# A change to a kernel

A Trainium2 kernel in raw Bass. Each change is traced through the code before it is run; then its result is given, and at the end why.

## The inputs

From the reference program:

~~~python
kernel_name = 'mk_adj_preln_d2_adj_r2_819f32'
~~~

The reference program's inputs, by name, type and shape:

~~~text
x: float32 [3327, 256]
adj: float32 [3327, 3327]
L0_gnn_W1: float32 [256, 64]
L0_gnn_W2: float32 [64, 64]
L0_gnn_W3: float32 [256, 64]
L0_gnn_U1: float32 [2, 256, 256]
L0_gnn_U2: float32 [2, 256, 256]
L0_gnn_U3: float32 [2, 256, 256]
L0_gnn_gamma: float32 [256]
L0_gnn_beta: float32 [256]
L1_gnn_weight: float32 [256, 256]
L1_gnn_bias: float32 [256]
L1_gnn_node_w: float32 [256, 1]
L1_gnn_edge_w: float32 [256, 256]
~~~

## The kernel

This version passes the check below. Parts that the changes do not touch are left out, as marked.

~~~python
from contextlib import ExitStack
import numpy as np
import concourse.bass as bass
from concourse import mybir
ALU = mybir.AluOpType
ACT = mybir.ActivationFunctionType
F32 = mybir.dt.float32
F16 = mybir.dt.float16
BF16 = mybir.dt.bfloat16
I8 = mybir.dt.int8
AX = mybir.AxisListType
P = 128
N = 3327
NT = -(-N // P)
NPAD = NT * P
D = 256
DA = 64
KC = D // P
HALF = NT // 2
CH = 512
NCH = -(-N // CH)
NPAIR = NT // 2
GRP = 4
NGRP = -(-NT // GRP)
EPS = 1e-5
P_NUC = 0.9
NEG_BIG = -9000000000000000.0
BISECT = 19
LOG_STEP = 8.0
LEAST = 0.9 * (1 - P_NUC) / N
HROW = D + 1 + NT
TRIPLES = -(-NT // 3)
BEATS = 2 * BISECT + 2
LAST = TRIPLES - 1
FIRST_PART = 10
APART = 14
HALVES = 8 * NT // LAST
MARGIN = 2.0 ** -19
PIECES = (0, 7, 14, 20, 26)
NPIECE = len(PIECES) - 1
class Own:
    def __init__(self, eng, sem):
        self.eng, self.sem, self.base, self.n = eng, sem, 0, 0
    def start(self, base):
        self.base, self.n = base, 0
    def link(self, ins):
        self.n += 1
        ins.then_inc(self.sem, 1)
        self.eng.wait_ge(self.sem, self.base + self.n)
def chunk_width(c):
    return min(CH, N - c * CH)
def group_blocks(q):
    return range(GRP * q, min(GRP * q + GRP, NT))
def program(nc, x, adjT, adjR, W1T, W2, W3, U1, U2, U3, gamma, beta, weight, bias, node_w, edge_w, ident_in, out):
    with ExitStack() as ctx:
        def scratch(name, shape):
            return nc.dram_tensor(name, shape, F32, kind="Internal").ap()
# ... lines 58 to 63 left out
        psum = [ctx.enter_context(nc.psum_tensor(f"bank{b}", [P, CH], F32)) for b in range(8)]
        def sb_in(stack):
            return lambda name, shape, dt: stack.enter_context(nc.sbuf_tensor(name, shape, dt))
        def sem_in(stack):
            held = []
            def sem(name):
                held.append(stack.enter_context(nc.semaphore(name)))
                return held[-1]
            def cleared():
                with nc.Block() as block:
                    @block.gpsimd
                    def _(pool):
                        for s in held:
                            pool.sem_clear(s)
            return sem, cleared
        sb = sb_in(ctx)
        ident = sb("ident", [P, P], F32)
        rinv = sb("rinv", [P, NT], F32)
        cinv = sb("cinv", [P, NT], F32)
        csum = sb("csum", [P, NT], F32)
        with ExitStack() as l0:
            sb0 = sb_in(l0)
            later = [sb0(n, [P, NPAD], F16) for n in ("qs1", "kh1", "kl1")]
            with ExitStack() as s0:
                sbs = sb_in(s0)
                qs, kh2, kl2 = (sbs(n, [P, NPAD], F16) for n in ("qs0", "kh0", "kl0"))
                wq2 = sbs("wq2", [P, KC, P], F32)
                wk2 = sbs("wk2", [P, KC, P], F32)
                hb = sbs("hb", [P, NT, HROW], F32)
                phase_h(nc, sem_in, psum, sb_in, locals())
                layer_step(nc, sem_in, psum, sb_in, 0, (qs, kh2, kl2), hb, hb, locals())
            with ExitStack() as s1:
                sbs = sb_in(s1)
                x2 = sbs("x2", [P, NT, 2 * D], F32)
                xab = sbs("xab", [P, NT, D], F32)
                layer_step(nc, sem_in, psum, sb_in, 1, later, x2, xab, locals())
        with ExitStack() as l1:
            sb1 = sb_in(l1)
            hth = sb1("hth", [P, KC, NPAD], F16)
            htl = sb1("htl", [P, KC, NPAD], F16)
            sup = sb1("sup", [P, NT, 2 * D], F16)
            natt_in = sb1("natt_in", [P, NT], F32)
            adj = sb1("e_adj", [P, 3, NPAD], F32)
            adj_in = [l1.enter_context(nc.semaphore(f"e_adj_in{i}")) for i in range(3)]
            phase_mid(nc, sem_in, psum, sb_in, locals())
            phase_edges(nc, sem_in, psum, sb_in, locals())
def phase_h(nc, sem_in, psum, sb_in, env):
    x, W1T, W2, W3, ident_in = env["x"], env["W1T"], env["W2"], env["W3"], env["ident_in"]
    ident, hb = env["ident"], env["hb"]
    qs, kh2, kl2, wq2, wk2 = (env[n] for n in ("qs", "kh2", "kl2", "wq2", "wk2"))
    BATCH = (0, 2, 6, 10, 14, 18, 22, 26)
    NB = len(BATCH) - 1
    psW, psX, psK = psum[0], psum[1:4], psum[4:8]
    with ExitStack() as c:
# ... lines 118 to 128 left out
        S = {n: sem("h_" + n) for n in (
# ... lines 130 to 135 left out
            def load(i):
                tiles = slice(BATCH[i], BATCH[i + 1])
                sp.dma_start(xs[:, tiles, :], x[:, tiles, :]).then_inc(x_in[i], 16)
# ... lines 139 to 149 left out
        def _(pool):
# ... lines 151 to 164 left out
            def keep(t):
                pool.wait_ge(S["q_high"], t + 1)
                nc.gpsimd.tensor_copy(qs[0:DA, t * P:(t + 1) * P], q16[0:DA, t % 4, :]).then_inc(S["q_kept"], 1)
            own.link(nc.gpsimd.memset(power[:], -0.5))
            for i in range(NB + 2):
# ... lines 170 to 175 left out
        def _(dve):
            own = Own(dve, S["own_dve"])
            def statistics(i):
                dve.wait_ge(x_in[i], 16)
                for t in range(BATCH[i], BATCH[i + 1]):
                    own.link(nc.vector.bn_stats(stat[:, t], xs[:, t]))
                for t in range(BATCH[i], BATCH[i + 1]):
                    nc.vector.bn_aggr(mv[:, t], stat[:, t]).then_inc(S["moments"], 1)
            def low_parts(t):
                cols = slice(t * P, (t + 1) * P)
                dve.wait_ge(S["k_high"], t + 1)
                dve.wait_ge(S["q_high"], t + 1)
                nc.vector.tensor_tensor(kl2[:, cols], psK[t % 4][:, 0:P], kh2[:, cols], ALU.subtract)
                nc.vector.tensor_tensor(qs[DA:P, cols], psK[t % 4][DA:P, P:2 * P], q16[DA:P, t % 4, :], ALU.subtract).then_inc(S["qk_low"], 1)
            statistics(0)
            statistics(1)
# ... lines 192 to 199 left out
        def _(act):
            def positive(t):
                batch = next(i for i in range(NB) if BATCH[i + 1] > t)
                act.wait_ge(S["roots_ready"], batch + 1)
                nc.scalar.activation(hb[:, t, 0:D], xs[:, t], ACT.Relu, scale=inv[:, t:t + 1], bias=nmr[:, t:t + 1]).then_inc(S["h_ready"], 1)
            def columns(t):
                act.wait_ge(S["xt_done"], t + 1)
                if t >= 2:
                    act.wait_ge(S["qk_done"], t - 1)
                nc.scalar.activation(xT[:, t % 2], psX[t % 3][:, 0:D].rearrange("p (c n) -> p c n", c=KC), ACT.Copy).then_inc(S["xt_ready"], 1)
            def high_parts(t):
                act.wait_ge(S["qk_done"], t + 1)
                nc.scalar.activation(kh2[:, t * P:(t + 1) * P], psK[t % 4][:, 0:P], ACT.Copy).then_inc(S["k_high"], 1)
                if t >= 4:
                    act.wait_ge(S["qk_low"], t - 3)
                    act.wait_ge(S["q_kept"], t - 3)
                nc.scalar.activation(q16[:, t % 4, :], psK[t % 4][:, P:2 * P], ACT.Copy).then_inc(S["q_high"], 1)
            act.wait_ge(S["w12_done"], 1)
            for half in range(2):
# ... lines 219 to 228 left out
        def _(pe):
            def turn(t):
                pe.wait_ge(S["h_ready"], t + 1)
                if t >= 3:
                    pe.wait_ge(S["xt_ready"], t - 2)
                for k in range(KC):
                    last = nc.tensor.transpose(psX[t % 3][:, k * P:(k + 1) * P], hb[:, t, k * P:(k + 1) * P], ident[:])
                last.then_inc(S["xt_done"], 1)
            def project(t):
                pe.wait_ge(S["xt_ready"], t + 1)
                if t >= 4:
                    pe.wait_ge(S["qk_low"], t - 3)
                for n, w in enumerate((wk2, wq2)):
                    for k in range(KC):
                        last = nc.tensor.matmul(psK[t % 4][:, n * P:(n + 1) * P], w[:, k, :], xT[:, t % 2, k, :], start=(k == 0), stop=(k == KC - 1))
                last.then_inc(S["qk_done"], 1)
            pe.wait_ge(S["w12_in"], 32)
            for k in range(KC):
# ... lines 247 to 257 left out
def due(b, start, stop, count):
    def before(x):
        return min(max(x - start, 0), stop - start) * count // (stop - start)
    return range(before(b), before(b + 1))
def roles(g):
    return [r for r in (0, 1, 2) if 3 * g + r < NT]
def load_order(g):
    return [r for r in ((1, 0) if g == LAST else (2, 0, 1)) if r in roles(g)]
def home(g, r):
    return 3 * (g % 2) + (2 - r if g == LAST else (r + g // 2) % 3)
def rate(it):
    if it + 1 < BISECT:
        up = 2.0 ** (LOG_STEP / 2 ** (it + 1))
        return up, 1.0 / up
    return 1.0 - MARGIN, 2.0 ** (-LOG_STEP / 2 ** it) * (1.0 - MARGIN)
def layer_step(nc, sem_in, psum, sb_in, s, qk, s_op, a_op, env):
# ... lines 274 to 277 left out
    SW = D * (s + 1)
    SN = SW + (1 - s)
    SX = NT if s == 0 else 0
    tag = f"s{s}_"
    NSLAB = 2 if s else 3
    RSX, RXA = (1, 2) if s else (6, 3)
    TURN, STRIDE = 21, 5
    psL, psT, psA, psS = psum[0:2], psum[2:4], psum[4:6], psum[6:8]
    LOADS = [(g, r) for g in range(TRIPLES) for r in load_order(g)]
    DONE = [(g, r) for g in range(TRIPLES) for r in roles(g)]
    USES = []
    ITEMS = ("turn", "su", "zu", "qk") if s == 0 else ()
# ... lines 290 to 295 left out
    PLACE = {use: v for v, use in enumerate(USES)}
    def sweeps(g, b):
        return [HALVES * g + h for h in due(b, 12 if s == 1 and g == 0 else 3, BEATS - 1, HALVES)] if g < LAST else []
    SWEPT = {}
    for g in range(LAST):
        for b in range(BEATS):
            for h in sweeps(g, b):
                if h % (2 * NPIECE) == 2 * NPIECE - 1:
                    beat = (g, b + 3) if b + 3 < 2 * BISECT else (g + 1, b + 3 - 2 * BISECT)
                    SWEPT.setdefault(beat, []).append(h // (2 * NPIECE))
    with ExitStack() as c:
# ... lines 307 to 312 left out
        wT = sb(tag + "wT", [P, 2, CH], F32)
        sx_out = sb(tag + "sx_out", [P, RSX, SW], F32)
        xa_out = sb(tag + "xa_out", [P, RXA, D], F32)
        mx = sb(tag + "mx", [P, 6, NCH], F32)
        nb, Z, target, mid, hit, mass, kept, rk = (
            sb(tag + n, [P, 6], F32) for n in ("nb", "Z", "target", "mid", "hit", "mass", "kept", "rk"))
        cnt, gap, base, over, sgn, fac, mean = (sb(tag + n, [P, 1], F32) for n in ("cnt", "gap", "base", "over", "sgn", "fac", "mean"))
        u12 = sb(tag + "u12", [P, KC, 2 * D], F32)
        S = {n: sem(tag + n) for n in (
            "lg_done", "lg_free", "nb_ready", "exp_done", "w_ready", "rk_ready", "tr_done", "ev_done", "ax_done",
            "acc_free", "slab_used", "sa_free", "rows_zero", "a_eval", "a_begun", "a_base", "a_over", "a_sgn", "a_fac", "a_mid",
            "weights")}
        if s == 0:
            strip = sb("strip", [P, 2, 7 * P], F32)
            strip_in = [sem(f"strip_in{i}") for i in range(2)]
            parts = sb("parts", [P, NT, 1 + NT], F32)
            u3 = sb("s0_u3", [P, KC, 2 * D], F32)
            xT = sb("s0_xT", [P, 2 * KC, P], F32)
            su_out = sb("s0_su_out", [P, 2 * D], F32)
            zu_out = sb("s0_zu_out", [P, 2 * D], F32)
            q16 = sb("s0_q16", [P, P], F16)
            wq2, wk2 = env["wq2"], env["wk2"]
            qs1, kh1, kl1 = env["later"]
            S.update({n: sem(tag + n) for n in (
                "col_done", "csum_done", "rsum_ready", "rinv_ready", "turned", "xt_ready", "xt_stored", "su_done", "su_taken", "su_stored",
                "zu_done", "zu_taken", "zu_stored", "qk_done", "k_high", "q_high", "qk_low", "q_kept")})
        else:
            xT = sb("s1_xT", [P, 2, D], F32)
            xt_in = [sem(f"s1_xt_in{i}") for i in range(2)]
            x2_in = [sem(f"s1_x2_in{i}") for i in range(NPIECE)]
            S.update({n: sem(tag + n) for n in ("xab_in", "sx_stored", "c_own", "cinv_ready", "x2_ready")})
            xa_stored = [sem(f"{tag}xa_stored{i}") for i in range(2)]
        slab_in = [sem(f"{tag}slab_in{i}") for i in range(NSLAB)]
        mass_done = [sem(f"{tag}mass{r}") for r in range(2)]
        begun, mid_ready, hit_ready = ([sem(f"{tag}{n}{r}") for r in range(2)] for n in ("begun", "mid", "hit"))
        def st(t, g, r):
            k = 3 * (g % 2) + r
            return t[:, k:k + 1]
        def row(g, r):
            return rows[:, home(g, r), 0:N]
        def w2d(ap):
            return ap.rearrange("(c p) n -> p c n", p=P)
        def bank_of(kind, i):
            return psT[PLACE[kind, i] % 2]
        c.callback(cleared)
        block = c.enter_context(nc.Block())
        @block.sync
        def _(sp):
            def strips(i):
                t, p = divmod(i, NPIECE)
                n = PIECES[p + 1] - PIECES[p]
                if i >= NSLAB:
                    sp.wait_ge(S["slab_used"], i - NSLAB + 1)
                sp.dma_start(slab[:, i % NSLAB, 0:n, :], adjT[t, :, PIECES[p]:PIECES[p + 1], :]).then_inc(slab_in[i % NSLAB], 16)
                if s == 0:
                    if i >= 2:
                        sp.wait_ge(S["slab_used"], i - 1)
                    sp.dma_start(strip[:, i % 2, 0:n * P], adjR[t, :, PIECES[p] * P:PIECES[p + 1] * P]).then_inc(strip_in[i % 2], 16)
                elif p == 0:
                    if t >= 2:
                        sp.wait_ge(S["slab_used"], NPIECE * (t - 1))
                    sp.dma_start(xT[:, t % 2], sxT_d[t]).then_inc(xt_in[t % 2], 16)
            if s == 1:
                for p in range(NPIECE):
                    tiles = slice(PIECES[p], PIECES[p + 1])
                    sp.dma_start(s_op[:, tiles, :], su_d[tiles].rearrange("t p d -> p t d")).then_inc(x2_in[p], 16)
            for i in range(NSLAB):
                strips(i)
            sp.dma_start(u12[:, :, 0:D], w2d(U1[1 - s])).then_inc(S["weights"], 16)
            sp.dma_start(u12[:, :, D:2 * D], w2d(U2[1 - s])).then_inc(S["weights"], 16)
            if s == 0:
                for k in range(2):
                    sp.dma_start(u3[:, :, k * D:(k + 1) * D], w2d(U3[k])).then_inc(S["weights"], 16)
            else:
                sp.dma_start(a_op[:], zu_d[:, :, D:2 * D].rearrange("t p d -> p t d")).then_inc(S["xab_in"], 16)
            for i in range(NSLAB, NPIECE * NT):
                strips(i)
        @block.gpsimd
        def _(pool):
            if s == 0:
                for t in range(NT):
                    pool.wait_ge(S["q_high"], t + 1)
                    nc.gpsimd.tensor_copy(qs1[0:DA, t * P:(t + 1) * P], q16[0:DA, :]).then_inc(S["q_kept"], 1)
        @block.scalar
        def _(act):
            def exponent(l):
                g, r = LOADS[l]
                act.wait_ge(S["nb_ready"], l + 1)
                nc.scalar.activation(row(g, r), row(g, r), ACT.Exp, bias=st(nb, g, r),
                                     accum_out=st(Z, g, r)).then_inc(S["exp_done"], 1)
            def begin(g, r):
                act.wait_ge(S["exp_done"], LOADS.index((g, r)) + 1)
                nc.scalar.activation(st(target, g, 2), st(Z, g, r), ACT.Copy, scale=2.0 * P_NUC).then_inc(S["a_begun"], 1)
                nc.scalar.activation(st(mid, g, 2), st(Z, g, r), ACT.Copy, scale=-LEAST * 2.0 ** LOG_STEP).then_inc(S["a_begun"], 1)
                act.wait_ge(S["a_begun"], 2 * (g + 1))
            def sides(g, it):
                up, down = rate(it)
                last = -1.0 if it + 1 == BISECT else 1.0
                nc.scalar.activation(base[:], st(mid, g, 2), ACT.Identity, scale=float(N), bias=st(target, g, 2)).then_inc(S["a_base"], 1)
                nc.scalar.activation(fac[:], st(mid, g, 2), ACT.Copy, scale=last * (down - up) / 2).then_inc(S["a_fac"], 1)
                nc.scalar.activation(mean[:], st(mid, g, 2), ACT.Copy, scale=last * (down + up) / 2).then_inc(S["a_fac"], 1)
            def above(g, n):
                act.wait_ge(S["a_base"], n + 1)
                act.wait_ge(S["a_eval"], 2 * n + 1)
                nc.scalar.activation(over[:], cnt[:], ACT.Identity, scale=st(mid, g, 2), bias=base[:]).then_inc(S["a_over"], 1)
            def settle(g, n):
                act.wait_ge(S["a_over"], n + 1)
                act.wait_ge(S["a_eval"], 2 * n + 2)
                nc.scalar.activation(sgn[:], gap[:], ACT.Sign, scale=-2.0, bias=over[:]).then_inc(S["a_sgn"], 1)
                act.wait_ge(S["a_sgn"], n + 1)
                act.wait_ge(S["a_fac"], 2 * n + 2)
                nc.scalar.activation(st(mid, g, 2), sgn[:], ACT.Identity, scale=fac[:], bias=mean[:]).then_inc(S["a_mid"], 1)
                act.wait_ge(S["a_mid"], n + 1)
            def evacuate(n):
                w = P * len(group_blocks(n % NGRP))
                act.wait_ge(S["tr_done"], n + 1)
                if n >= 2:
                    act.wait_ge(S["ax_done"], n - 1)
                nc.scalar.activation(wT[:, n % 2, 0:w], bank_of("quad", n)[:, 0:w], ACT.Copy).then_inc(S["ev_done"], 1)
            def attended(f):
                act.wait_ge(S["ax_done"], NGRP * (f + 1))
                act.wait_ge(S["rk_ready"], f + 1)
                if s == 0 and f >= RXA:
                    act.wait_ge(S["turned"], f - RXA + 1)
                if s == 1 and f >= RXA:
                    act.wait_ge(xa_stored[f % 2], 16 * (f // 2))
                nc.scalar.activation(xa_out[:, f % RXA], psA[f % 2][:, 0:D], ACT.Copy, scale=rk[:, f % 6:f % 6 + 1]).then_inc(S["acc_free"], 1)
                if s == 1:
                    act.wait_ge(S["acc_free"], f + 1)
                    act.dma_start(xa_d[f], xa_out[:, f % 2]).then_inc(xa_stored[f % 2], 16)
            def swept(t):
                act.wait_ge(S["slab_used"], NPIECE * (t + 1))
                if s == 0 and t >= RSX:
                    act.wait_ge(S["turned"], t - RSX + 1)
                if s == 1 and t >= 1:
                    act.wait_ge(S["sx_stored"], 16 * t)
                if s == 0:
                    nc.scalar.activation(parts[:, t, :], psS[t % 2][:, D:SN + NT], ACT.Copy).then_inc(S["col_done"], 1)
                nc.scalar.activation(sx_out[:, t % RSX], psS[t % 2][:, 0:SW], ACT.Copy).then_inc(S["sa_free"], 1)
                if s == 1:
                    act.wait_ge(S["sa_free"], t + 1)
                    act.dma_start(sx_d[t], sx_out[:, 0]).then_inc(S["sx_stored"], 16)
            def columns(t):
                act.wait_ge(S["turned"], t + 1)
                if t >= 1:
                    act.wait_ge(S["qk_done"], t)
                    act.wait_ge(S["xt_stored"], 16 * t)
                nc.scalar.activation(xT[:], bank_of("turn", t).rearrange("p (c n) -> p c n", n=P), ACT.Copy).then_inc(S["xt_ready"], 1)
            def send_columns(t):
                act.wait_ge(S["xt_ready"], t + 1)
                act.dma_start(sxT_d[t], flat(xT[:, 0:KC, :])).then_inc(S["xt_stored"], 16)
            def mixed(t):
                act.wait_ge(S["su_done"], t + 1)
                act.wait_ge(S["rinv_ready"], t // 3 + 1)
                if t >= 1:
                    act.wait_ge(S["su_stored"], 16 * t)
                nc.scalar.activation(su_out[:, 0:D], bank_of("su", t)[:, 0:D], ACT.Copy, scale=rinv[:, t:t + 1]).then_inc(S["su_taken"], 1)
                nc.scalar.activation(su_out[:, D:2 * D], bank_of("su", t)[:, D:2 * D], ACT.Copy).then_inc(S["su_taken"], 1)
            def send_mixed(t):
                act.wait_ge(S["su_taken"], 2 * (t + 1))
                act.dma_start(su_d[t], su_out[:]).then_inc(S["su_stored"], 16)
            def mixed_attended(t):
                act.wait_ge(S["zu_done"], t + 1)
                if t >= 1:
                    act.wait_ge(S["zu_stored"], 16 * t)
                nc.scalar.activation(zu_out[:], bank_of("zu", t)[:], ACT.Copy).then_inc(S["zu_taken"], 1)
            def send_attended(t):
                act.wait_ge(S["zu_taken"], t + 1)
                act.dma_start(zu_d[t], zu_out[:]).then_inc(S["zu_stored"], 16)
            def high_parts(t):
                act.wait_ge(S["qk_done"], t + 1)
                nc.scalar.activation(kh1[:, t * P:(t + 1) * P], bank_of("qk", t)[:, 0:P], ACT.Copy).then_inc(S["k_high"], 1)
                if t >= 1:
                    act.wait_ge(S["qk_low"], t)
                    act.wait_ge(S["q_kept"], t)
                nc.scalar.activation(q16[:], bank_of("qk", t)[:, P:2 * P], ACT.Copy).then_inc(S["q_high"], 1)
            def item(t, after):
                if after == 1:
# ... lines 491 to 501 left out
            def beats(g, h):
                if g == LAST:
                    return (2 * h, 2 * h + 1) if h <= NGRP + 3 else (h + NGRP + 4,)
                return (h,)
# ... lines 506 to 522 left out
            def fill_end(r, b):
                t = 3 * LAST + r
                for q in due(b, 1, 1 + NGRP, NGRP):
                    evacuate(NGRP * t + q)
                if b == 9:
                    attended(t)
                if s == 0:
                    item(t, b - 9)
            act.wait_ge(S["rows_zero"], 1)
            for l in range(3):
                exponent(l)
            for g in range(TRIPLES):
                r, rounds = (1, FIRST_PART) if g == LAST else (2, BISECT)
                begin(g, r)
                for it in range(rounds):
                    n = BISECT * g + it
                    nc.scalar.activation(adump[:], row(g, r), ACT.Sign, bias=st(mid, g, 2), accum_out=cnt[:]).then_inc(S["a_eval"], 1)
                    sides(g, it)
                    for b in beats(g, 2 * it):
                        fill(g, b)
                    above(g, n)
                    act.wait_ge(S["a_eval"], 2 * n + 1)
                    nc.scalar.activation(adump[:], row(g, r), ACT.Relu, bias=st(mid, g, 2), accum_out=gap[:]).then_inc(S["a_eval"], 1)
                    for b in beats(g, 2 * it + 1):
                        fill(g, b)
                    settle(g, n)
            for b in range(2 * FIRST_PART + NGRP + 4, 2 * BISECT):
                fill(LAST, b)
            for r in roles(LAST):
                for b in range(APART + 1):
                    fill_end(r, b)
            if s == 0:
                for n in ("xt_stored", "su_stored", "zu_stored"):
                    act.wait_ge(S[n], 16 * NT)
            else:
                act.wait_ge(S["sx_stored"], 16 * NT)
                for i in range(2):
                    act.wait_ge(xa_stored[i], 16 * (NT // 2))
        @block.vector
        def _(dve):
            def take(n):
                l, ch = divmod(n, NCH)
                g, r = LOADS[l]
                w = chunk_width(ch)
                if ch == 0 and g >= 2:
                    old = next(q for q in roles(g - 2) if home(g - 2, q) == home(g, r))
                    dve.wait_ge(S["tr_done"], NGRP * (3 * (g - 2) + old + 1))
                dve.wait_ge(S["lg_done"], n + 1)
                nc.vector.tensor_scalar(rows[:, home(g, r), ch * CH:ch * CH + w], psL[n % 2][:, 0:w], 1.0, None, ALU.mult, ALU.max,
                                        accum_out=mx[:, home(g, r), ch:ch + 1]).then_inc(S["lg_free"], 1)
            def highest(l):
                g, r = LOADS[l]
                dve.wait_ge(S["lg_free"], NCH * (l + 1))
                nc.vector.tensor_reduce(st(nb, g, r), mx[:, home(g, r)], AX.X, ALU.max, negate=True).then_inc(S["nb_ready"], 1)
            def begin(g, r):
                dve.wait_ge(S["exp_done"], LOADS.index((g, r)) + 1)
                nc.vector.tensor_scalar(st(target, g, r), st(Z, g, r), P_NUC, None, ALU.mult).then_inc(begun[r], 1)
                nc.vector.tensor_scalar(st(mid, g, r), st(Z, g, r), LEAST * 2.0 ** LOG_STEP, None, ALU.mult).then_inc(begun[r], 1)
            def evaluate(g, it, r):
                n = BISECT * g + it
                if it == 0:
                    dve.wait_ge(begun[r], 2 * (g + 1))
                else:
                    dve.wait_ge(mid_ready[r], n)
                if n + r >= 1:
                    dve.wait_ge(mass_done[1 - r], n + r)
                nc.vector.scalar_tensor_tensor(out=dump[:], in0=row(g, r), scalar=st(mid, g, r), in1=row(g, r),
                                               op0=ALU.is_gt, op1=ALU.mult, accum_out=st(mass, g, r)).then_inc(mass_done[r], 1)
            def judge(g, it, r):
                n = BISECT * g + it
                up, down = rate(it)
                dve.wait_ge(mass_done[r], n + 1)
                nc.vector.tensor_scalar(st(hit, g, r), st(mass, g, r), st(target, g, r), up - down, ALU.is_ge, ALU.mult).then_inc(hit_ready[r], 1)
            def move(g, it, r):
                n = BISECT * g + it
                dve.wait_ge(hit_ready[r], n + 1)
                nc.vector.tensor_scalar(st(mid, g, r), st(hit, g, r), rate(it)[1], st(mid, g, r), ALU.add, ALU.mult).then_inc(mid_ready[r], 1)
            def alone(it):
                n = BISECT * LAST + it
                if it == 0:
                    dve.wait_ge(begun[0], 2 * (LAST + 1))
                    dve.wait_ge(mass_done[1], n)
                else:
                    dve.wait_ge(mid_ready[0], n)
                nc.vector.scalar_tensor_tensor(out=dump[:], in0=row(LAST, 0), scalar=st(mid, LAST, 0), in1=row(LAST, 0),
                                               op0=ALU.is_gt, op1=ALU.mult, accum_out=st(mass, LAST, 0)).then_inc(mass_done[0], 1)
                judge(LAST, it, 0)
                move(LAST, it, 0)
            def take_over():
                dve.wait_ge(S["a_mid"], BISECT * LAST + FIRST_PART)
                nc.vector.tensor_scalar(st(target, LAST, 1), st(Z, LAST, 1), P_NUC, None, ALU.mult).then_inc(begun[1], 1)
                nc.vector.tensor_scalar(st(mid, LAST, 1), st(mid, LAST, 2), -1.0, None, ALU.mult).then_inc(mid_ready[1], 1)
# ... lines 615 to 628 left out
            def cut(g, r):
                f = 3 * g + r
                if r == 2:
                    dve.wait_ge(S["a_mid"], BISECT * (g + 1))
                elif (g, r) == (LAST, 1):
                    dve.wait_ge(mid_ready[1], BISECT * TRIPLES - FIRST_PART + 1)
                else:
                    dve.wait_ge(mid_ready[r], BISECT * (g + 1))
                nc.vector.scalar_tensor_tensor(out=row(g, r), in0=row(g, r), scalar=st(mid, g, r), in1=row(g, r),
                                               op0=ALU.is_gt, op1=ALU.mult,
                                               accum_out=kept[:, f % 6:f % 6 + 1]).then_inc(S["w_ready"], 1)
            def scale(f):
                dve.wait_ge(S["w_ready"], f + 1)
                if f >= 6:
                    dve.wait_ge(S["acc_free"], f - 5)
                nc.vector.reciprocal(rk[:, f % 6:f % 6 + 1], kept[:, f % 6:f % 6 + 1]).then_inc(S["rk_ready"], 1)
            def row_sums(g):
                n = len(roles(g))
                dve.wait_ge(S["col_done"], 3 * g + n)
                nc.vector.tensor_scalar(parts[:, 3 * g:3 * g + n, 0], parts[:, 3 * g:3 * g + n, 0], 1e-12, None, ALU.max).then_inc(S["rsum_ready"], 1)
            def row_rates(g):
                n = len(roles(g))
                dve.wait_ge(S["rsum_ready"], g + 1)
                nc.vector.reciprocal(rinv[:, 3 * g:3 * g + n], parts[:, 3 * g:3 * g + n, 0]).then_inc(S["rinv_ready"], 1)
            def low_parts(t):
                cols = slice(t * P, (t + 1) * P)
                dve.wait_ge(S["k_high"], t + 1)
                dve.wait_ge(S["q_high"], t + 1)
                nc.vector.tensor_tensor(kl1[:, cols], bank_of("qk", t)[:, 0:P], kh1[:, cols], ALU.subtract)
                nc.vector.tensor_tensor(qs1[DA:P, cols], bank_of("qk", t)[DA:P, P:2 * P], q16[DA:P, :], ALU.subtract).then_inc(S["qk_low"], 1)
            def column_rates():
                nc.vector.tensor_scalar(csum[:], csum[:], 1.0, None, ALU.add).then_inc(S["c_own"], 1)
                dve.wait_ge(S["c_own"], 1)
                nc.vector.tensor_scalar(csum[:], csum[:], 1e-12, None, ALU.max).then_inc(S["c_own"], 1)
                dve.wait_ge(S["c_own"], 2)
                nc.vector.reciprocal(cinv[:], csum[:]).then_inc(S["cinv_ready"], 1)
            def scale_operand(p):
                n = PIECES[p + 1] - PIECES[p]
                dve.wait_ge(S["cinv_ready"], 1)
                dve.wait_ge(x2_in[p], 16)
                back = s_op[:, PIECES[p]:PIECES[p + 1], D:2 * D]
                nc.vector.tensor_tensor(back, back, cinv[:, PIECES[p]:PIECES[p + 1]].unsqueeze(2).to_broadcast([P, n, D]),
                                        ALU.mult).then_inc(S["x2_ready"], 1)
            nc.vector.memset(rows[:, :, N:NPAD], 0.0).then_inc(S["rows_zero"], 1)
            if s == 1:
                column_rates()
            for n in range(3 * NCH):
                take(n)
                if n % NCH == NCH - 1:
                    highest(n // NCH)
            def between(g, b):
                if g >= 1 and b == 2:
                    cut(g - 1, 2)
                if g >= 1 and b == 3:
                    for q in roles(g - 1):
                        scale(3 * (g - 1) + q)
                if s == 0 and g >= 1:
                    if b == 10:
                        row_sums(g - 1)
                    if b == 11:
                        row_rates(g - 1)
                    for q in roles(g - 1):
                        if b == TURN + STRIDE * q + 6:
                            low_parts(3 * (g - 1) + q)
                if s == 1 and g == 0:
                    for p in range(NPIECE):
                        if b == 2 + 3 * p:
                            scale_operand(p)
                if g + 1 < TRIPLES:
                    loads = len(roles(g + 1))
                    start = 35 - 9 * loads
                    for n in due(b - 1, start, 35, NCH * loads):
                        if n % NCH == NCH - 1:
                            highest(3 * (g + 1) + n // NCH)
                    for n in due(b, start, 35, NCH * loads):
                        take(3 * NCH * (g + 1) + n)
            for g in range(LAST):
                for r in range(2):
                    begin(g, r)
                for it in range(BISECT):
                    for r in range(2):
                        evaluate(g, it, r)
                        if it + r >= 1:
                            move(g, it + r - 1, 1 - r)
                        judge(g, it, r)
                        between(g, 2 * it + r)
                cut(g, 0)
                move(g, BISECT - 1, 1)
                cut(g, 1)
            begin(LAST, 0)
            for e in range(2 * BISECT - FIRST_PART):
                if e < BISECT:
                    alone(e)
                else:
                    go_on(FIRST_PART + e - BISECT)
                if e == 2:
                    cut(LAST - 1, 2)
                    for q in roles(LAST - 1):
                        scale(3 * (LAST - 1) + q)
                if s == 0 and e == 8:
                    row_sums(LAST - 1)
                    row_sums(LAST)
                if s == 0 and e == 9:
                    row_rates(LAST - 1)
                    row_rates(LAST)
                if e == BISECT - 1:
                    cut(LAST, 0)
                    scale(3 * LAST)
                    take_over()
                if s == 0 and e in (17, 19, 21):
                    low_parts(3 * (LAST - 1) + (e - 17) // 2)
                if s == 0 and e == 23:
                    nc.vector.tensor_reduce(csum[:], parts[:, :, 1:1 + NT].rearrange("p t j -> p j t"), AX.X, ALU.add).then_inc(S["csum_done"], 1)
                if s == 0 and e == 26:
                    low_parts(3 * LAST)
            cut(LAST, 1)
# ... lines 745 to 748 left out
        def _(pe):
            def logits(n):
                l, ch = divmod(n, NCH)
                g, r = LOADS[l]
                t = 3 * g + r
                w = chunk_width(ch)
                if n >= 2:
                    pe.wait_ge(S["lg_free"], n - 1)
                cols = slice(ch * CH, ch * CH + w)
                lhs = qs[:, t * P:(t + 1) * P]
                nc.tensor.matmul(psL[n % 2][:, 0:w], lhs, kh2[:, cols], start=True, stop=False)
                nc.tensor.matmul(psL[n % 2][:, 0:w], lhs, kl2[:, cols], start=False, stop=True).then_inc(S["lg_done"], 1)
# ... lines 761 to 789 left out
            def claim(kind, i):
                v = PLACE[kind, i]
                if v >= 2:
# ... lines 793 to 795 left out
                    if old == "turn":
                        pe.wait_ge(S["xt_ready"], j + 1)
                    if old == "su":
                        pe.wait_ge(S["su_taken"], 2 * (j + 1))
                    if old == "zu":
                        pe.wait_ge(S["zu_taken"], j + 1)
                    if old == "qk":
                        pe.wait_ge(S["qk_low"], j + 1)
                return psT[v % 2]
            def transposes(n):
                f, q = divmod(n, NGRP)
                g, r = DONE[f]
                if q == 0:
                    pe.wait_ge(S["w_ready"], f + 1)
                bank = claim("quad", n)
                for k, j in enumerate(group_blocks(q)):
                    ins = nc.tensor.transpose(bank[:, k * P:(k + 1) * P], rows[:, home(g, r), j * P:(j + 1) * P], ident[:])
                ins.then_inc(S["tr_done"], 1)
            def attend(n):
                f, q = divmod(n, NGRP)
                if q == 0 and f >= 2:
                    pe.wait_ge(S["acc_free"], f - 1)
                if s == 1 and n == 0:
                    pe.wait_ge(S["xab_in"], 16)
                pe.wait_ge(S["ev_done"], n + 1)
                for k, j in enumerate(group_blocks(q)):
                    ins = nc.tensor.matmul(psA[f % 2][:, 0:D], wT[:, n % 2, k * P:(k + 1) * P], a_op[:, j, 0:D],
                                           start=(j == 0), stop=(j == NT - 1))
                ins.then_inc(S["ax_done"], 1)
            def turn(t):
                pe.wait_ge(S["sa_free"], t + 1)
                pe.wait_ge(S["acc_free"], t + 1)
                bank = claim("turn", t)
                for k in range(KC):
                    nc.tensor.transpose(bank[:, k * P:(k + 1) * P], sx_out[:, t % RSX, k * P:(k + 1) * P], ident[:])
                for k in range(KC):
                    ins = nc.tensor.transpose(bank[:, (KC + k) * P:(KC + k + 1) * P], xa_out[:, t % RXA, k * P:(k + 1) * P], ident[:])
                ins.then_inc(S["turned"], 1)
            def mix_swept(t):
                if t == 0:
                    pe.wait_ge(S["weights"], 64)
                pe.wait_ge(S["xt_ready"], t + 1)
                bank = claim("su", t)
                for k in range(KC):
                    ins = nc.tensor.matmul(bank[:], xT[:, k, :], u12[:, k, :], start=(k == 0), stop=(k == KC - 1))
                ins.then_inc(S["su_done"], 1)
            def mix_attended(t):
                bank = claim("zu", t)
                nc.tensor.matmul(bank[:], xT[:, KC, :], u3[:, 0, :], start=True, stop=False)
                nc.tensor.matmul(bank[:, 0:D], ident[:], s_op[:, t, 0:D], start=False, stop=False, skip_group_check=True)
                nc.tensor.matmul(bank[:], xT[:, KC + 1, :], u3[:, 1, :], start=False, stop=True).then_inc(S["zu_done"], 1)
            def project(t):
                bank = claim("qk", t)
                for n, w in enumerate((wk2, wq2)):
                    for k in range(KC):
                        ins = nc.tensor.matmul(bank[:, n * P:(n + 1) * P], w[:, k, :], xT[:, KC + k, :], start=(k == 0), stop=(k == KC - 1))
                ins.then_inc(S["qk_done"], 1)
            pe.wait_ge(S["rows_zero"], 1)
            for n in range(3 * NCH):
                logits(n)
            def item(t, after):
                if after == 0:
                    turn(t)
                if after == 2:
                    mix_swept(t)
                if after == 3:
                    mix_attended(t)
                if after == 4:
                    project(t)
# ... lines 865 to 891 left out
def flat(ap):
    return ap.rearrange("p a d -> p (a d)")
def phase_mid(nc, sem_in, psum, sb_in, env):
# ... lines 895 to 897 left out
    LAG = 3
    RING = 8
    CELLS = 3
    psH, psR = psum[0:4], psum[4:8]
    with ExitStack() as c:
# ... lines 903 to 920 left out
        S = {n: sem("m_" + n) for n in (
# ... lines 922 to 926 left out
        def _(sp):
            def w2d(ap):
                return ap.rearrange("(c p) n -> p c n", p=P)
            def load(t):
                u = t % RING
                sp.dma_start(tin[:, u, 0:2, :].rearrange("p a d -> p (a d)"), sx_d[t]).then_inc(t_in[u], 16)
                sp.dma_start(tin[:, u, 2, :], xa_d[t]).then_inc(t_in[u], 16)
                sp.dma_start(tin[:, u, 3, :], zu_d[t, :, 0:D]).then_inc(t_in[u], 16)
                sp.dma_start(tin[:, u, 4, :], env["x"][:, t, :]).then_inc(t_in[u], 16)
            load(0)
            load(1)
            sp.dma_start(gam[:], env["gamma"]).then_inc(S["norm_in"], 16)
            sp.dma_start(bet[:], env["beta"]).then_inc(S["norm_in"], 16)
            for t in range(2, RING):
                load(t)
            sp.dma_start(ew[:], w2d(env["edge_w"])).then_inc(S["weights"], 16)
            sp.dma_start(wt[:], w2d(env["weight"])).then_inc(S["weights"], 16)
            sp.dma_start(nw[:, :, 0], env["node_w"]).then_inc(S["weights"], 16)
            for t in range(NT):
                sp.wait_ge(S["x1_ready"], t + 1)
# ... lines 947 to 949 left out
                if t in (6, 10, 14):
                    k = (t - 6) // 4
                    sp.dma_start(env["adj"][:, k], env["adjR"][k]).then_inc(env["adj_in"][k], 16)
            for u in range(6):
                sp.wait_ge(x1_stored[u], 16 * len(range(u, NT, 6)))
        @block.gpsimd
        def _(pool):
            own = Own(pool, S["own_pool"])
            def side_sums(t):
                u = t % RING
                pool.wait_ge(t_in[u], 64 * (t // RING + 1))
                nc.gpsimd.tensor_tensor(tin[:, u, 3], tin[:, u, 3], tin[:, u, 2], ALU.add).then_inc(S["sum_ready"], 1)
                if t == 0:
                    pool.wait_ge(S["norm_in"], 32)
                nc.gpsimd.tensor_tensor(tin[:, u, 4], tin[:, u, 4], bet[:], ALU.add).then_inc(S["sum_ready"], 1)
            def inverse_roots(i):
                k = i % CELLS
                pool.wait_ge(S["moments"], 4 * i + 2 if i < NPAIR else 4 * NPAIR)
                if i >= CELLS:
                    pool.wait_ge(S["h2_ready"], 2 * (i - CELLS))
# ... lines 970 to 991 left out
            def add_up(t):
                u, k = t % 4, t % RING
                dve.wait_ge(t_in[k], 64 * (t // RING + 1))
                dve.wait_ge(S["sum_ready"], 2 * t + 1)
                own.link(nc.vector.scalar_tensor_tensor(out=y[:, u], in0=tin[:, k, 0], scalar=rinv[:, t:t + 1], in1=tin[:, k, 3],
                                                        op0=ALU.mult, op1=ALU.add))
                nc.vector.scalar_tensor_tensor(out=y[:, u], in0=tin[:, k, 1], scalar=cinv[:, t:t + 1], in1=y[:, u],
                                               op0=ALU.mult, op1=ALU.add).then_inc(S["y_ready"], 1)
            def statistics(v, m, w):
                for k in range(2):
                    own.link(nc.vector.bn_stats(stat[:, w + k], v[:, m + k]))
            def moments(i, w):
                for k in range(2):
                    nc.vector.bn_aggr(mv[:, i % CELLS, w + k], stat[:, w + k]).then_inc(S["moments"], 1)
            def normalize(t):
                i, k = divmod(t, 2)
                u, m, cell = t % 4, t % 6, i % CELLS
                own.link(nc.vector.scalar_tensor_tensor(out=y[:, u], in0=y[:, u], scalar=mv[:, cell, k, 0:1], in1=gam[:],
                                                        op0=ALU.subtract, op1=ALU.mult))
                dve.wait_ge(S["sum_ready"], 2 * t + 2)
                if t >= 6:
                    dve.wait_ge(x1_stored[m], 16 * (t // 6))
                    dve.wait_ge(S["h2_ready"], t - 5)
                nc.vector.scalar_tensor_tensor(out=x1[:, m], in0=y[:, u], scalar=inv[:, cell, k:k + 1], in1=tin[:, t % RING, 4],
                                               op0=ALU.mult, op1=ALU.add).then_inc(S["x1_ready"], 1)
            def low_parts(t):
                cols = slice(t * P, (t + 1) * P)
                dve.wait_ge(S["hi_ready"], 2 * (t + 1))
                nc.vector.tensor_tensor(htl[:, :, cols], psR[t % 4][:, 0:D].rearrange("p (c n) -> p c n", c=KC), hth[:, :, cols], ALU.subtract)
                nc.vector.tensor_tensor(sup[:, t, D:2 * D], psR[t % 4][:, D:2 * D], sup[:, t, 0:D], ALU.subtract)
                nc.vector.tensor_copy(natt_in[:, t:t + 1], psH[t % 4][:, D:D + 1]).then_inc(S["pr_taken"], 1)
# ... lines 1023 to 1044 left out
            def positive(t):
                i, k = divmod(t, 2)
                cell = (i + 1) % CELLS
                act.wait_ge(S["roots_ready"], i + 2)
                if t >= 4:
                    act.wait_ge(S["ht_done"], t - 3)
                nc.scalar.activation(h2[:, t % 4], x1[:, t % 6], ACT.Relu, scale=inv[:, cell, 2 + k:3 + k],
                                     bias=nmr[:, cell, 2 + k:3 + k]).then_inc(S["h2_ready"], 1)
            def columns(t):
                act.wait_ge(S["ht_done"], t + 1)
                if t >= 4:
                    act.wait_ge(S["pr_done"], t - 3)
                nc.scalar.activation(hT[:, t % 4], psH[t % 4][:, 0:D].rearrange("p (c n) -> p c n", c=KC), ACT.Copy).then_inc(S["ht_ready"], 1)
            def high_parts(t):
                cols = slice(t * P, (t + 1) * P)
                act.wait_ge(S["pr_done"], t + 1)
                nc.scalar.activation(hth[:, :, cols], psR[t % 4][:, 0:D].rearrange("p (c n) -> p c n", c=KC), ACT.Copy).then_inc(S["hi_ready"], 1)
                nc.scalar.activation(sup[:, t, 0:D], psR[t % 4][:, D:2 * D], ACT.Copy).then_inc(S["hi_ready"], 1)
# ... lines 1063 to 1071 left out
            def turn(t):
                pe.wait_ge(S["h2_ready"], t + 1)
                if t >= 4:
                    pe.wait_ge(S["pr_taken"], t - 3)
                for k in range(KC):
                    last = nc.tensor.transpose(psH[t % 4][:, k * P:(k + 1) * P], h2[:, t % 4, k * P:(k + 1) * P], ident[:])
                last.then_inc(S["ht_done"], 1)
# ... lines 1079 to 1097 left out
def phase_edges(nc, sem_in, psum, sb_in, env):
# ... lines 1099 to 1102 left out
    AHEAD = 2
    with ExitStack() as c:
# ... lines 1105 to 1118 left out
        S = {n: sem("e_" + n) for n in (
# ... lines 1120 to 1125 left out
        def _(sp):
            for t in range(2):
                sp.dma_start(xr[:, t], x1_d[:, t, :]).then_inc(xr_in[t], 16)
            sp.dma_start(bias[:], env["bias"]).then_inc(S["bias_in"], 16)
            for t in range(NT - 3):
                sp.wait_ge(S["w_ready"], t + 1)
                sp.dma_start(adj[:, t % 3], adjR[t + 3]).then_inc(adj_in[t % 3], 16)
# ... lines 1133 to 1151 left out
            def exponent(t):
                act.wait_ge(S["nb_ready"], t + 1)
                nc.scalar.activation(em[:, t % 3, 0:N], em[:, t % 3, 0:N], ACT.Exp, bias=nb[:, t % 3:t % 3 + 1],
                                     accum_out=den[:, t % 3:t % 3 + 1]).then_inc(S["exp_done"], 1)
            def store(t):
                act.wait_ge(S["out_ready"], t + 1)
                act.dma_start(out[:, t, :], o[:, t % 2]).then_inc(stored[t % 2], 16)
                if t + 2 < NT:
                    act.dma_start(xr[:, t % 2], x1_d[:, t + 2, :]).then_inc(xr_in[t % 2], 16)
# ... lines 1161 to 1181 left out
            def penalty(t):
                dve.wait_ge(adj_in[t % 3], 16 * (t // 3 + 1))
                if t >= 2:
                    dve.wait_ge(S["lg_free"], NCH * (t - 1))
                nc.vector.tensor_scalar(pen[:, t % 2, 0:N], adj[:, t % 3, 0:N], 0.0, NEG_BIG, ALU.is_le, ALU.mult).then_inc(S["pen_ready"], 1)
            def take(t, ch):
                n = NCH * t + ch
                w = chunk_width(ch)
                if ch == 0 and t >= 3:
                    dve.wait_ge(S["tr_done"], NGRP * (t - 2))
                dve.wait_ge(S["lg_done"], n + 1)
                if ch == 0:
                    dve.wait_ge(S["pen_ready"], t + 1)
                cols = slice(ch * CH, ch * CH + w)
                nc.vector.tensor_tensor(em[:, t % 3, cols], psL[n % 2][:, 0:w], pen[:, t % 2, cols], ALU.add).then_inc(S["lg_free"], 1)
            def highest(t):
                dve.wait_ge(S["lg_free"], NCH * (t + 1))
                nc.vector.tensor_reduce(nb[:, t % 3:t % 3 + 1], em[:, t % 3, 0:N], AX.X, ALU.max, negate=True).then_inc(S["nb_ready"], 1)
            def finish(t):
                u = t % 2
                nc.vector.reciprocal(fac[:, u:u + 1], den[:, t % 3:t % 3 + 1]).then_inc(S["fac_ready"], 1)
                dve.wait_ge(S["fac_ready"], 2 * t + 1)
                nc.vector.tensor_scalar(fac[:, u:u + 1], fac[:, u:u + 1], natt[:, t:t + 1], None, ALU.mult).then_inc(S["fac_ready"], 1)
                if t >= 2:
                    dve.wait_ge(stored[u], 16 * (t // 2))
                dve.wait_ge(S["ax_done"], NGRP * (t + 1))
                dve.wait_ge(S["fac_ready"], 2 * t + 2)
                dve.wait_ge(S["xr_ready"], t + 1)
                nc.vector.scalar_tensor_tensor(out=o[:, u], in0=psA[u][:, 0:D], scalar=fac[:, u:u + 1], in1=xr[:, u],
                                               op0=ALU.mult, op1=ALU.add).then_inc(S["out_ready"], 1)
# ... lines 1212 to 1250 left out
            def scores(t, ch):
                n = NCH * t + ch
                w = chunk_width(ch)
                rows, cols = slice(t * P, (t + 1) * P), slice(ch * CH, ch * CH + w)
                if n >= 2:
                    pe.wait_ge(S["lg_free"], n - 1)
                bank = psL[n % 2][:, 0:w]
                for i, (lhs, rhs) in enumerate(((hth, hth), (hth, htl), (htl, hth))):
                    for k in range(KC):
                        ins = nc.tensor.matmul(bank, lhs[:, k, rows], rhs[:, k, cols], start=(i + k == 0), stop=(i + k == 3))
                ins.then_inc(S["lg_done"], 1)
            def transposes(t, q):
                n = NGRP * t + q
                if q == 0:
                    pe.wait_ge(S["w_ready"], t + 1)
                if n >= 4:
                    pe.wait_ge(S["lo_done"], n - 3)
                for k, j in enumerate(group_blocks(q)):
                    ins = nc.tensor.transpose(psT[n % 4][:, k * P:(k + 1) * P], em[:, t % 3, j * P:(j + 1) * P], ident[:])
                ins.then_inc(S["tr_done"], 1)
            def attend(t, q):
                n = NGRP * t + q
                if q == 0 and t >= 2:
                    pe.wait_ge(S["out_ready"], t - 1)
                pe.wait_ge(S["lo_done"], n + 1)
                acc = psA[t % 2][:, 0:D]
                for k, j in enumerate(group_blocks(q)):
                    blk = slice(k * P, (k + 1) * P)
                    nc.tensor.matmul(acc, wh[:, n % 4, blk], sup[:, j, 0:D], start=(j == 0), stop=False)
                    nc.tensor.matmul(acc, wh[:, n % 4, blk], sup[:, j, D:2 * D], start=False, stop=False)
                    ins = nc.tensor.matmul(acc, wl[:, n % 4, blk], sup[:, j, 0:D], start=False, stop=(j == NT - 1))
                ins.then_inc(S["ax_done"], 1)
# ... lines 1283 to 1294 left out
_OUT = (P, NT, D)
def kernel(**inputs):
# ... lines 1297 to 1303 left out
    def wide(v):
        return np.ascontiguousarray(np.broadcast_to(v[None, :], (P, v.shape[0])))
# ... lines 1306 to 1318 left out
    args = {k: nc.dram_tensor(k + "_dram", v.shape, mybir.dt.from_np(v.dtype), kind="ExternalInput").ap() for k, v in arrays.items()}
    out = nc.dram_tensor("out_dram", _OUT, F32, kind="ExternalOutput").ap()
# ... lines 1321 to 1325 left out
~~~

## The check

Each version is built for the chip and then run in the instruction-level simulator with its race detector on. The run must end, and the outputs must be finite and agree with the reference within bounds. A version can fail by a data race, a semaphore race, a deadlock, NaN or inf, wrong values, a read of memory that it has not written, or a refusal by the build. The simulator fills memory that was never written with NaN and refuses most reads of bytes that still belong to an earlier tile.

## Change 1, to the kernel above

~~~diff
--- before.py
+++ after.py
@@ -84,6 +84,7 @@
         with ExitStack() as l0:
             sb0 = sb_in(l0)
             later = [sb0(n, [P, NPAD], F16) for n in ("qs1", "kh1", "kl1")]
+            kept_in = {n: l0.enter_context(nc.semaphore("s0_" + n)) for n in ("xt_stored", "su_stored", "zu_stored")}
             with ExitStack() as s0:
                 sbs = sb_in(s0)
                 qs, kh2, kl2 = (sbs(n, [P, NPAD], F16) for n in ("qs0", "kh0", "kl0"))
@@ -331,11 +332,12 @@
             su_out = sb("s0_su_out", [P, 2 * D], F32)
             zu_out = sb("s0_zu_out", [P, 2 * D], F32)
             q16 = sb("s0_q16", [P, P], F16)
+            S.update(env["kept_in"])
             wq2, wk2 = env["wq2"], env["wk2"]
             qs1, kh1, kl1 = env["later"]
             S.update({n: sem(tag + n) for n in (
-                "col_done", "csum_done", "rsum_ready", "rinv_ready", "turned", "xt_ready", "xt_stored", "su_done", "su_taken", "su_stored",
-                "zu_done", "zu_taken", "zu_stored", "qk_done", "k_high", "q_high", "qk_low", "q_kept")})
+                "col_done", "csum_done", "rsum_ready", "rinv_ready", "turned", "xt_ready", "su_done", "su_taken",
+                "zu_done", "zu_taken", "qk_done", "k_high", "q_high", "qk_low", "q_kept")})
         else:
             xT = sb("s1_xT", [P, 2, D], F32)
             xt_in = [sem(f"s1_xt_in{i}") for i in range(2)]
@@ -373,6 +375,8 @@
                         sp.wait_ge(S["slab_used"], NPIECE * (t - 1))
                     sp.dma_start(xT[:, t % 2], sxT_d[t]).then_inc(xt_in[t % 2], 16)
             if s == 1:
+                for n in ("xt_stored", "su_stored", "zu_stored"):
+                    sp.wait_ge(env["kept_in"][n], 16 * NT)
                 for p in range(NPIECE):
                     tiles = slice(PIECES[p], PIECES[p + 1])
                     sp.dma_start(s_op[:, tiles, :], su_d[tiles].rearrange("t p d -> p t d")).then_inc(x2_in[p], 16)
@@ -551,10 +555,7 @@
             for r in roles(LAST):
                 for b in range(APART + 1):
                     fill_end(r, b)
-            if s == 0:
-                for n in ("xt_stored", "su_stored", "zu_stored"):
-                    act.wait_ge(S[n], 16 * NT)
-            else:
+            if s == 1:
                 act.wait_ge(S["sx_stored"], 16 * NT)
                 for i in range(2):
                     act.wait_ge(xa_stored[i], 16 * (NT // 2))
@@ -669,6 +670,9 @@
                 back = s_op[:, PIECES[p]:PIECES[p + 1], D:2 * D]
                 nc.vector.tensor_tensor(back, back, cinv[:, PIECES[p]:PIECES[p + 1]].unsqueeze(2).to_broadcast([P, n, D]),
                                         ALU.mult).then_inc(S["x2_ready"], 1)
+            if s == 1:
+                for n in ("xt_stored", "su_stored", "zu_stored"):
+                    dve.wait_ge(env["kept_in"][n], 16 * NT)
             nc.vector.memset(rows[:, :, N:NPAD], 0.0).then_inc(S["rows_zero"], 1)
             if s == 1:
                 column_rates()
@@ -703,10 +707,11 @@
                     for n in due(b, start, 35, NCH * loads):
                         take(3 * NCH * (g + 1) + n)
             for g in range(LAST):
-                for r in range(2):
-                    begin(g, r)
+                begin(g, 0)
                 for it in range(BISECT):
                     for r in range(2):
+                        if it == 0 and r == 1:
+                            begin(g, 1)
                         evaluate(g, it, r)
                         if it + r >= 1:
                             move(g, it + r - 1, 1 - r)
~~~

### Trace

1. The diff, hunk by hunk.
 - `program`: three semaphores `kept_in` (`s0_xt_stored`, `s0_su_stored`, `s0_zu_stored`) are entered on `l0`, outside every `sem_in`.
 - `layer_step`, s = 0: `S.update(env["kept_in"])`, and the three names leave the phase's own list.
 - sync, s = 1: three waits for 16 * NT = 416 before the first load.
 - scalar: the final waits for 416 on these names at s = 0 are removed.
 - vector, s = 1: the same three waits come before the `rows` memset.
 - vector: `begin(g, 1)` moves from before the rounds to just before `evaluate(g, 0, 1)`.

2. Do the names resolve? `kept_in` is a local of `program` before either `layer_step(..., locals())`, so `env["kept_in"]` exists for s = 0 and s = 1. The scalar engine still uses `S["xt_stored"]`, `S["su_stored"]` and `S["zu_stored"]`, now filled by the update. Every printed use of these keys at s = 0 is covered. No SBUF is added.

3. Are the counts right? `send_columns(t)` adds 16 to `xt_stored` for each t, and likewise `send_mixed` and `send_attended`. With NT = 26 each ends at 416. The stores do not mix their increments. `columns(t)` waits for 16 * t before writing `xT`, and store t follows `xt_ready` t + 1. `mixed` and `mixed_attended` do the same for t >= 1. At t = 0 no wait is needed, at t = 13 the wait is 208, and at t = 25 it is 400. Only one store per semaphore is in flight, as the Trainium skill's DMA page asks for completion counts. The waits for 416 are therefore reachable and exact.

4. Can a store still in flight at the end of layer 0 read a buffer that layer 1 overwrites? The last stores read `xT`, `su_out` and `zu_out`, which leave with stack `c`; layer 1 may put other tensors on those bytes.
 - sync: its first action at s = 1 is the three waits, so `s_op`, `slab` and `xT` loads follow them.
 - vector: the waits precede the memset, and `column_rates` comes later.
 - scalar: it begins with `act.wait_ge(S["rows_zero"], 1)`, which only the memset after the waits raises.
 - tensor: `pe.wait_ge(S["rows_zero"], 1)` precedes the logits, and it writes PSUM only.
 - gpsimd does nothing at s = 1; the clearing block touches semaphores only.
 Each writer is held, so the SBUF overlap closes.

5. Is DRAM covered? `su_d`, `zu_d` and `sxT_d` are read at s = 1 by sync, after 416 on all three. `phase_mid` reads `zu_d` and `sx_d` on sync later, and `xa_d` after layer 1's own final waits, which stay under `if s == 1`. This closes too.

6. Does the clearing of layer 0's semaphores meet a late increment? `cleared` clears only `held`. The three late stores raise `kept_in`, which is not in `held`, so no store can add to a cleared count. That is the point of the move.

7. The moved `begin(g, 1)`. Trip g = 0: `begin(0, 0)`, `evaluate(0, 0, 0)` on `begun[0]` >= 2, `judge`, `between(0, 0)`, then `begin(0, 1)`, `evaluate(0, 0, 1)` on `begun[1]` >= 2 and `mass_done[0]` >= 1, then `move(0, 0, 0)`. `begin(0, 1)` waits for `exp_done` >= 3 (LOADS order 2, 0, 1), which the scalar engine reaches before its own rounds. In g = 4 the wait is 15 and `begun[1]` reaches 10; in g = 7 it is 24 and 16. `begin(g, 1)` writes columns 3 * (g % 2) + 1 of `target` and `mid`; `evaluate(g, 0, 0)` and `judge` touch column 3 * (g % 2). For takes, `due(0, 8, 35, 21)` is empty, so `between(g, 0)` adds no logits. A later wait on one engine, with no other engine waiting on `begun`, makes no cycle. For LAST only `begin(LAST, 0)` and `take_over` are used, unchanged.

8. What becomes of `kept_in` after layer 1? Nothing printed clears them. In the earlier version the three came from `sem`, so `held.append` put them in the list and `pool.sem_clear(s)` zeroed them at the end of layer 0. Now `l0` closes with each holding 416. The next semaphores entered are in `l1`: `adj_in = [... f"e_adj_in{i}" ... for i in range(3)]`, again three of them.

9. Does a released semaphore's number come back with its value? The allocator is not printed. The code itself clears every phase's semaphores just before their release, while the one uncleared set, `adj_in`, lives to the end of the program. That pattern fits an allocator that hands numbers on without zeroing. The `kept_in` numbers are released last from `l0`, so a lowest-first or last-released-first allocator would give them to `adj_in`. Names that only ever get fresh numbers would make this harmless.

10. Consequence under reuse. `penalty(t)` waits `adj_in[t % 3]` >= 16 * (t // 3 + 1): 16 for t = 0, 32 for t = 3, 144 for t = 25. All lie below 416, so every one passes at once. The loads `sp.dma_start(adj[:, t % 3], adjR[t + 3])` go out after `w_ready` t + 1, and nothing else ties their landing to `penalty(t + 3)` on the vector engine. The Trainium skill's DMA page says only the full completion count shows that data has landed. The read of `adj[:, t % 3, 0:N]` for t >= 3 would then be unordered with the load's write.

11. Weighing. The layer boundary, the counts and the moved `begin` close. The one place left open is the uncleared value 416 at the end of `l0`, in a program that otherwise clears before each release. If the numbers are reused, the waits on `adj_in` leave the read of `adj` for t >= 3 unordered against its DMA. If they are not, the riskiest access is layer 1's write over `xT` and `su_out`, closed by the vector waits before `rows_zero`. The forecast leans to the data race, with real doubt because the allocator is unseen.

Verdict before the run: it fails with a data race (chance of passing: 45 in 100).

### Result

The version passed the check. It also gave the right result on a Trainium2 chip.

## Why change 1 passed

A near version failed with a data race:

~~~text
RaceCondition: Single-core race (core 0)
WRITE(s1_mx) without proper synchronization with prior op READ(s0_xT) that updates s0_xt_stored to 416, but this WRITE only waited on s0_xt_stored >= 400. The prior op is SDMA packets on HWDGE queue of Activation (qActDynamicHW) engines 0,1,2,3,4,5,6,7,8,9,10,11,12,13,14,15 (#75 on engine 0).
Prior Instruction I-5525 : ACT DMACopy wait:S[s0_xt_ready]>=26 out=[dt.float32@sxT_d_set+819200:[[256, 128], [1, 256]]] in=[dt.float32@s0_xT_set:[[512, 128], [1, 256]]] queue=qActDynamicHW mode=Copy oob_is_err=True cce_op=AluOpType.bypass single_packet=False ant_dge_precooked=True  update:S[s0_xt_stored]+=16
[cut]
~~~

From that version to this one:

~~~diff
--- before.py
+++ after.py
@@ -671,4 +671,7 @@
                 nc.vector.tensor_tensor(back, back, cinv[:, PIECES[p]:PIECES[p + 1]].unsqueeze(2).to_broadcast([P, n, D]),
                                         ALU.mult).then_inc(S["x2_ready"], 1)
+            if s == 1:
+                for n in ("xt_stored", "su_stored", "zu_stored"):
+                    dve.wait_ge(env["kept_in"][n], 16 * NT)
             nc.vector.memset(rows[:, :, N:NPAD], 0.0).then_inc(S["rows_zero"], 1)
             if s == 1:
~~~

The easiest place to break was the layer boundary. The change drops the scalar engine's final waits for 416, so the last stores may still be reading `xT`, `su_out` and `zu_out` when layer 1 reuses those bytes.

The line that keeps this right is vector's `dve.wait_ge(env["kept_in"][n], 16 * NT)`, for all three names, before the `rows` memset. With NT = 26 it demands 416. The memset raises `rows_zero`, and scalar and tensor both begin by waiting for that. Sync has its own three waits.

The near version differs by lacking exactly these vector waits. Its message names `WRITE(s1_mx)` against I-5525, the store to `sxT_d` reading `s0_xT`, with only 400 waited for. In `take`, `accum_out=mx[...]` is the printed write to `mx`. It follows `lg_done`, and the first logits use operands kept from layer 0, so sync's waits do not order it. The 400 matches `act.wait_ge(S["xt_stored"], 16 * t)` at t = 25.

The rule comes from the message and from the Trainium skill's DMA page: only the full increment shows that a transfer is complete. The passing version also gave the right result on the chip; the near version on a chip is not run.

The trace in hindsight. Step 4 found the true risk and its closing line. The verdict went wrong at steps 9 and 10. Step 9 asked "Does a released semaphore's number come back with its value?", said that the allocator is not printed, and still let "fits an allocator that hands numbers on without zeroing" carry the forecast. Step 10 then built an `adj` race on it.

The printed code shows only that `kept_in` is not in `held`. It gives no number to `adj_in` and no starting value, so the code supports no race there. The passing run reported none; why the value did no harm is not shown.

Step 11's "a program that otherwise clears before each release" is also false: `adj_in` is entered directly on `l1` and is likewise in no `held` list, as step 9 itself had noted. The counts in steps 3, 7 and 10 (416, 400, 24 and 16, 144) recount correctly.

To carry over. When the wait for a phase's last DMA stores moves into the next phase, check that every engine that can write the reused SBUF is held by the full count, directly or through a semaphore raised after that wait; a wait on the sync queue alone did not cover vector here.
